# A change to a kernel

A Trainium2 kernel in raw Bass. Each change is traced through the code before it is run; then its result is given, and at the end why.

## The inputs

The reference program's inputs, by name, type and shape:

~~~text
x: float32 [6250, 64]
src: int32 [206250]
dst: int32 [206250]
edge_type_8: int32 [206250]
edge_weight: float32 [206250]
L0_gnn_conv_W: float32 [4, 64, 64]
L0_gnn_conv_b: float32 [4, 64]
L0_gnn_att_W: float32 [4, 1, 128]
L0_gnn_conv_nw: float32 [4, 64]
L0_gnn_conv_nb: float32 [4, 64]
L0_gnn_hid_W: float32 [4, 64, 64]
L0_gnn_hid_b: float32 [4, 64]
L0_gnn_hid_nw: float32 [4, 64]
L0_gnn_hid_nb: float32 [4, 64]
L1_gnn_head_w: float32 [64]
L1_gnn_head_b: float32 [1]
L1_gnn_tail_w: float32 [64]
L1_gnn_tail_b: float32 [1]
L1_gnn_rel_w: float32 [8]
L2_gnn_W1_root: float32 [64, 64]
L2_gnn_W1_rel: float32 [64, 64]
L2_gnn_b1: float32 [64]
L2_gnn_W2_root: float32 [64, 64]
L2_gnn_W2_rel: float32 [64, 64]
L2_gnn_b2: float32 [64]
~~~

## The kernel

This version passes the check below. Parts that the changes do not touch are left out, as marked.

~~~python
from contextlib import ExitStack
import concourse.bass as bass
from concourse import mybir
F32 = mybir.dt.float32
BF16 = mybir.dt.bfloat16
U8 = mybir.dt.uint8
FP8 = mybir.dt.float8e4
I32 = mybir.dt.int32
U16 = mybir.dt.uint16
ALU = mybir.AluOpType
ACT = mybir.ActivationFunctionType
AX = mybir.AxisListType.X
P = 128
N = 6250
F = 64
E = 206250
NB = -(-N // P)
# ... lines 18 to 22 left out
LAYERS = 4
# ... lines 24 to 28 left out
NBK = CH // PB
TC = 108
LO = 112
H1 = 7
H2 = 8
HI = H1 * H2
BELOW = -2.0 ** 126
MID = 40
# ... lines 37 to 40 left out
KCOL = -(-NREC // P)
NRB = 74
NDB = NRB // 2
# ... lines 44 to 46 left out
HS = P // HC
PART = 4
EVERY = PART // 4
# ... lines 50 to 56 left out
FMAX = 3.4028234e38
ONE_FP8 = 56.0
TOP = 87.0
CAP = 1.0e38
# ... lines 61 to 70 stand in the diff
assert LO + 2 * H2 == P and LO * HI == NP and PB * HI <= 512
assert NRB * P == E // KC + N and NDB % 2 == 1 and TF % CH == 0 and TF % TC == 0 and NCH % OR == 0
def gnn(nc, x_in, src, dst, etype, eweight, conv_W, conv_b, att_W, conv_nw, conv_nb, hid_W, hid_b, hid_nw, hid_nb,
        head_w, head_b, tail_w, tail_b, rel_w, W1_root, W1_rel, b1, W2_root, W2_rel, b2, out):
    with ExitStack() as ctx:
        def sb(name, shape, dt=F32):
            return ctx.enter_context(nc.sbuf_tensor(name, shape, dt))
        def sem(name):
            return ctx.enter_context(nc.semaphore(name))
# ... lines 80 to 101 left out
        X = sb("X", [P, NB, F])
        V = sb("V", [P, NB, F])
        arena = space[:, 0:19360]
        flats = space[:, 19360:22600].rearrange("p (a t) -> p a t", a=2)
        cont = space[:, 22600:24220]
# ... lines 107 to 113 stand in the diff
        ones_row = sb("ones_row", [1, P])
        starts = sb("starts", [P, NB], I32)
# ... lines 116 to 125 left out
        small = sb("small", [P, 6, NB])
# ... lines 127 to 132 left out
        norms = sb("norms", [P, 4, LAYERS, F])
        relw = sb("relw", [P, NTYPES])
        epsb = sb("epsb", [P, 2])
        attw = sb("attw", [F, LAYERS, 2])
        convw = sb("convw", [F, LAYERS, F + 1])
        hidw = sb("hidw", [F, LAYERS, F + 1])
# ... lines 139 to 145 stand in the diff
        prevf = sb("prevf", [P, 1])
        keyd = sb("keyd", [P, KCOL], I32)
# ... lines 148 to 160 left out
        VF = V[:, :, :].rearrange("p j f -> p (j f)")
# ... lines 162 to 165 left out
        def view(at, n, dt=F32):
            v = arena[:, at:at + n]
            return v if dt == F32 else v.bitcast(dt)
        at = 0
# ... lines 170 to 172 left out
        at = 4 * TF
# ... lines 174 to 182 left out
        xin = view(0, NB * F).rearrange("p (j f) -> p j f", f=F)
# ... lines 184 to 190 left out
        at = NP + WIN
        A = space[:, at:at + 4 * NB * P].rearrange("p (h a s) -> p h a s", h=2, s=2 * P); at += 4 * NB * P
# ... lines 193 to 208 left out
        at = NP + WIN
# ... lines 210 to 219 left out
        def share(at, n, dt=F32):
# ... lines 221 to 226 left out
        padi = share(8400, P, I32)[0:16, :]
# ... lines 228 to 232 left out
        at = 1920 + KCOL * NRB // 2
# ... lines 234 to 244 left out
        rec_lo, rec_hi = rec8[:, :, 0:KC], rec8[:, :, KC:2 * KC]
        rec_dst = recs.bitcast(U16).rearrange("p (b e) -> p b e", e=2 * KC)[:, :, KC:2 * KC]
# ... lines 247 to 254 stand in the diff
        rows_ready = sem("rows_ready")
        w_psum = sem("w_psum")
# ... lines 257 to 264 left out
        x_ready = sem("x_ready"); xt_psum = sem("xt_psum"); xt_copied = sem("xt_copied")
# ... lines 266 to 269 left out
        last_ready = sem("last_ready"); row_psum = sem("row_psum"); crow_ready = sem("crow_ready")
        col_psum = sem("col_psum")
# ... lines 272 to 285 stand in the diff
        half_moved = sem("half_moved"); weight_rows = [sem(f"weight_rows{q}") for q in range(NWT)]; wt_psum = sem("wt_psum"); wt_split = sem("wt_split")
        pair_rows = [sem("pair_rows0"), sem("pair_rows1")]; pair_psum = sem("pair_psum"); pair_step = sem("pair_step"); sums_stored = sem("sums_stored"); sums_gathered = sem("sums_gathered")
# ... lines 288 to 293 left out
        acc_zero = sem("acc_zero"); split_ready = sem("split_ready"); adj_loaded = [sem("adj_loaded0"), sem("adj_loaded1")]
        cast_act = sem("cast_act"); cast_dve = sem("cast_dve"); applied = sem("applied"); row_ready = sem("row_ready")
# ... lines 296 to 302 stand in the diff
            n = (NB - 1) * P
# ... lines 304 to 310 stand in the diff
                if k == 1:
                    for q in range(3):
                        sp.dma_start(pad[E + q * 370:E + q * 370 + 370].rearrange("(a b) -> a b", a=10), fill).then_inc(padded, 16)
                elif k == 3:
                    sp.dma_start(pad[E:EP].rearrange("(a b) -> a b", a=10), fill.bitcast(F32)).then_inc(padded, 16)
# ... lines 316 to 322 stand in the diff
                sp.dma_start(norms[:, i, :, :].rearrange("p l f -> p (l f)"),
# ... lines 324 to 329 stand in the diff
                sp.dma_start(convw[:, :, F], conv_b.rearrange("l o -> o l")).then_inc(loaded, 16)
                sp.dma_start(hidw[:, :, 0:F], hid_W.rearrange("l o f -> o l f")).then_inc(loaded, 16)
                sp.dma_start(hidw[:, :, F], hid_b.rearrange("l o -> o l")).then_inc(loaded, 16)
                for i, (r, rel, b) in enumerate([(W1_root, W1_rel, b1), (W2_root, W2_rel, b2)]):
                    sp.dma_start(rootw[:, i, :], r).then_inc(loaded, 16)
                    sp.dma_start(biases[:, i, :], b.partition_broadcast(P)).then_inc(loaded, 16)
                    sp.dma_start(relsw[:, i, :], rel).then_inc(loaded, 16)
                for i, (w, b) in enumerate([(head_w, head_b), (tail_w, tail_b)]):
                    sp.dma_start(uv[0:F, LAYERS, i:i + 1], w.unsqueeze(1)).then_inc(loaded, 16)
                    sp.dma_start(uv[F:F + 1, LAYERS, i:i + 1], b.unsqueeze(1)).then_inc(loaded, 16)
                sp.wait_ge(padded, 16 * 10)
                for tile, pad in ((srcFi, src_pad), (dstFi, dst_pad)):
                    sp.dma_start(tile, pad.rearrange("(p t) -> p t", t=TF)).then_inc(loaded, 16)
# ... lines 343 to 349 stand in the diff
                sp.dma_start(keyd[:, 0:whole_k], first_dst[0:whole_k * P, :].rearrange("(k q) a -> q (k a)", q=P)).then_inc(key_loaded, 16)
                sp.dma_start(keyd[0:NREC - whole_k * P, whole_k:KCOL], first_dst[whole_k * P:NREC, :]).then_inc(key_loaded, 16)
# ... lines 352 to 358 left out
            def digits_in(h, chunk):
                for k, (lo, hi) in enumerate(parts_of):
# ... lines 361 to 370 left out
            with sp.Fori(1, NCH // OR) as i:
# ... lines 372 to 435 left out
            whole, tail = node_dram(x_in)
            sp.wait_ge(xin_zero, 1)
            sp.dma_start(xin[:, 0:NB - 1, :], whole).then_inc(x_back, 16)
# ... lines 439 to 493 left out
            sp.dma_start(x_d.rearrange("(j p) f -> p j f", p=P), X[:, :, :]).then_inc(x_stored, 16)
# ... lines 495 to 498 left out
            sp.dma_start(V[:, :, :], x_d.rearrange("(j p) f -> p j f", p=P)).then_inc(x_back, 16)
# ... lines 500 to 502 left out
            whole, tail = node_dram(out)
            sp.dma_start(whole, X[:, 0:NB - 1, :]).then_inc(out_stored, 16)
            sp.dma_start(tail, X[0:LAST, NB - 1, :]).then_inc(out_stored, 16)
            sp.wait_ge(out_stored, 32)
        @block.gpsimd
        def _(pool):
# ... lines 509 to 520 left out
            nc.gpsimd.memset(xT[:, NP:], 0.0).then_inc(xt_init, 1)
            pool.wait_ge(xt_init, 1)
            nc.gpsimd.memset(xT[F:F + 1, :], 1.0).then_inc(xt_init, 1)
# ... lines 524 to 579 left out
            pool.wait_ge(summed, NDB)
            nc.gpsimd.memset(xT[F:P, :], 0.0).then_inc(acc_zero, 1)
            pool.wait_ge(mm_psum, NMG)
# ... lines 583 to 589 stand in the diff
            for g in range(4):
                act.wait_ge(bb_psum, g + 1)
                nc.scalar.copy(base_bc[:, g * (TT // 4):(g + 1) * (TT // 4)], pb[g][:, 0:TT // 4]).then_inc(bb_copied, 1)
            turned = [0]
            def copy_xt(lo, hi):
                for j in range(lo, hi, 4):
                    n = min(4, hi - j) * P
# ... lines 597 to 602 stand in the diff
            for j in range(NB):
                if j >= 1:
                    act.wait_ge(counted, j)
                nc.scalar.activation(signs, base_bc, ACT.Sign, bias=gath[:, j:j + 1], scale=-1.0,
                                     accum_out=small[:, 0, j:j + 1]).then_inc(counted, 1)
            act.wait_ge(rp_copied, 1)
            nc.scalar.dma_start(rowptr_d[0:NP].rearrange("(j p) -> j p", p=P), rowbox[0:NB, 0, :]).then_inc(rp_stored, 16)
            nc.scalar.dma_start(rowptr_d[NP:NP + 1].unsqueeze(0), ones_row[0:1, 0:1]).then_inc(rp_stored, 16)
# ... lines 611 to 615 left out
            def square(lo, hi):
                asked[0] += 1
                act.wait_ge(square_me, asked[0])
                nc.scalar.activation(SQ[:, lo:hi, :], V[:, lo:hi, :], ACT.Square, scale=DOWN ** 0.5).then_inc(squared, 1)
# ... lines 620 to 627 stand in the diff
            for k in range(LAYERS):
                act.wait_ge(logit_ready, k + 1)
# ... lines 630 to 638 left out
                for g, part in enumerate(PARTS):
                    square(*part)
                    if g:
                        square(*PARTS[g - 1])
# ... lines 643 to 655 stand in the diff
            nc.scalar.activation(peF, peF, ACT.Exp).then_inc(exp_ready, 1)
            def pair(n, i, h, unit=True, mix=True, put=True):
                D = i * 2 + (n * NDB + h)
                fixed = isinstance(i, int)
                for k in range(2 * GU):
                    b, c = k // GU, (k % GU) * UC
                    if unit:
                        u = i * (4 * GU) + (n * NDB * 2 * GU + h * 2 * GU + k + 1)
                        if n == 0:
# ... lines 665 to 667 left out
                            nc.scalar.copy(adj16[:, b, :, c:c + UC],
                                           psum[:, k % 2, 0:UC * NB].rearrange("p (s a) -> p a s", a=NB)).then_inc(adj_made, 1)
# ... lines 670 to 672 left out
                        nc.scalar.copy(A[:, h, :, b * P:(b + 1) * P].rearrange("p a (w s) -> p w a s", w=2)[:, :, :, c:c + UC],
                                       psum[:, 2 + 2 * (k % 2):4 + 2 * (k % 2), 0:UC * NB].rearrange("p w (s a) -> p w a s", a=NB)).then_inc(wgt_made, 1)
# ... lines 675 to 682 left out
            def weighted_sum(n):
                pair(n, 0, 0, mix=False, put=False)
                pair(n, 0, 1, put=False)
                with act.Fori(1, NDB // 2) as i:
# ... lines 687 to 718 left out
        def _(pe):
            pe.wait_ge(identz, 2)
            pe.wait_ge(loaded, 16 * NLOAD)
            for l in range(LAYERS):
                mm = nc.tensor.matmul(pb[4][0:F + 1, 2 * l:2 * l + 2], convw[:, l, :], attw[:, l, :], start=True, stop=True)
            for l in range(LAYERS):
                mm = nc.tensor.transpose(pb[5][0:F + 1, l * F:(l + 1) * F], hidw[:, l, :], ident[0:F, 0:F])
            for l in range(2):
                mm = nc.tensor.transpose(pb[5][0:F, (LAYERS + l) * F:(LAYERS + l + 1) * F], rootw[:, l, :], ident[0:F, 0:F])
            for l in range(2):
                mm = nc.tensor.transpose(pb[4][0:F, 128 + l * F:128 + (l + 1) * F], relsw[:, l, :], ident[0:F, 0:F])
            mm.then_inc(w_psum, 1)
            pe.wait_ge(low_ready, 1)
            for c in range(TF // TC):
                if c >= 2:
                    pe.wait_ge(low_copied, c - 1)
                nc.tensor.transpose(tb[c % 2][0:TC, 0:P], srcF[:, c * TC:(c + 1) * TC], ident[:, :]).then_inc(low_psum, 1)
# ... lines 736 to 740 left out
            turned = [0]
            def turn(lo, hi):
                for j0 in range(lo, hi, 4):
                    turned[0] += 1
                    if turned[0] > 2:
                        pe.wait_ge(xt_copied, turned[0] - 2)
                    for j in range(j0, min(j0 + 4, hi)):
                        mm = nc.tensor.transpose(tb[(turned[0] - 1) % 2][0:F, (j - j0) * P:(j - j0 + 1) * P], X[:, j, :], ident[:, :])
                    mm.then_inc(xt_psum, 1)
                pe.wait_ge(xt_copied, turned[0])
# ... lines 751 to 755 left out
            def scalars(k, lo=0, hi=NB):
                for j in range(blocks_in(lo) if lo else 0, blocks_in(hi)):
                    mm = nc.tensor.matmul(pb[5 if k else 0][:, 2 * j:2 * j + 2], xT[0:F + 1, j * LO:j * LO + P], uv[:, k, :],
                                          start=True, stop=True)
                if hi == NB:
                    mm.then_inc(pq_psum, 1)
            def part_products(k, g):
                lo, hi = PARTS[g]
# ... lines 764 to 771 stand in the diff
                done = 0
                for g in range(len(PARTS)):
                    if g == len(PARTS) - 1:
                        pe.wait_ge(x_ready, 2 * k + 2)
                    else:
                        done += 1
                        pe.wait_ge(part_ready, k * BY_PART + done)
                    turn(*PARTS[g])
                    part_products(k, g)
                    if g:
                        done += 1
                    if g and k < LAYERS - 1:
                        pe.wait_ge(part_ready, k * BY_PART + done)
                        turn(*PARTS[g - 1])
                        scalars(k + 1, *PARTS[g - 1])
                if k < LAYERS - 1:
                    pe.wait_ge(x_ready, 2 * k + 3)
                    turn(*PARTS[-1])
                    scalars(k + 1, *PARTS[-1])
            def chunk_from(rows, h):
                for b in range(NBK):
                    for t in range(PB):
                        c = (b * PB + t) * P
                        for r in range(3):
                            mm = nc.tensor.matmul(pb[(h % 2) * NBK + b][:, t * HI:(t + 1) * HI], rows[:, h, c:c + P].bitcast(FP8),
                                                  table[:, r, :], start=(r == 0), stop=(r == 2))
                mm.then_inc(pick_psum, 1)
            def first_pick():
# ... lines 800 to 805 left out
                for phase, (lo, hi) in enumerate(PHASES):
                    with pe.Fori(lo, hi) as i:
# ... lines 808 to 812 left out
                    if phase == 1:
                        pe.wait_ge(rp_ready, 2)
                        nc.tensor.transpose(tb[0][0:NB, 0:P], small[:, 2, :], ident[:, :]).then_inc(rp_psum, 1)
                        pe.wait_ge(rp_loaded, 32)
                        nc.tensor.transpose(tb[1][:, 0:NB], rowbox[0:NB, 1, :],
                                            ident[0:NB, 0:NB]).then_inc(en_psum, 1)
                        nc.tensor.transpose(tb[1][0:LO, P:P + HI], rowbox[0:HI, 2, 0:LO], ident[0:HI, 0:HI]).then_inc(en_psum, 1)
                        pe.wait_ge(last_ready, 1)
                        nc.tensor.transpose(tb[0][0:1, 0:P], lastc[:, :], ident[:, :]).then_inc(row_psum, 1)
                        pe.wait_ge(last_ready, 2)
                        nc.tensor.transpose(tb[0][0:1, 0:P], lastc[:, :], ident[:, :]).then_inc(row_psum, 1)
# ... lines 824 to 847 left out
            def carry_row(n):
                pe.wait_ge(last_ready, n + 3)
                nc.tensor.transpose(tb[0][0:1, 0:P], lastc[:, :], ident[:, :]).then_inc(row_psum, 1)
            def carry_column(n, back=0):
                pe.wait_ge(crow_ready, n + 1)
                nc.tensor.transpose(tb[1][:, 0:1], row_b[0:1, back:P + back], ident[0:1, 0:1]).then_inc(col_psum, 1)
# ... lines 854 to 856 left out
            def products(n):
                for g in range(NMG):
                    if g >= 6:
                        pe.wait_ge(mm_read, n * NMG + g - 5)
                    for j in range(8 * g, min(8 * g + 8, NB)):
                        o = pb[g % 6][:, (j - 8 * g) * F:(j - 8 * g + 1) * F]
                        mm = nc.tensor.matmul(o, xT[:, j * P:(j + 1) * P], bothT[:, n, :], start=True, stop=True)
                    mm.then_inc(mm_psum, 1)
            def slots():
                pe.wait_ge(key_onehot, 1)
                for k in range(KCOL):
                    mm = nc.tensor.matmul(pb[5][:, 0:NRB], keylo[:, k, :], keyhi[:, k, :], start=(k == 0), stop=(k == KCOL - 1))
# ... lines 869 to 874 left out
            def codes():
                pe.wait_ge(lo_rows, 1)
                pe.wait_ge(hi_rows, 1)
                for g in range(CODES):
# ... lines 879 to 881 left out
                    for q in range(8 * (g // 2), min(8 * (g // 2) + 8, NDB)):
                        mm = nc.tensor.transpose(pb[g % 4].bitcast(BF16)[:, (q % 8) * P:(q % 8 + 1) * P], row[:, q * P:(q + 1) * P], ident_bf[:, :])
                    mm.then_inc(code_psum, 1)
                pe.wait_ge(code_read, CODES)
            def weights():
                for q in range(NWT):
# ... lines 888 to 890 left out
                    for j in range(4 * q, min(4 * q + 4, NDB)):
                        mm = nc.tensor.transpose(pb[q % 4][:, (j - 4 * q) * P:(j - 4 * q + 1) * P], wrow[:, j * P:(j + 1) * P], ident[:, :])
# ... lines 893 to 918 left out
            def products_of_unit(n, i, h, k):
# ... lines 920 to 923 left out
                if n == 0:
# ... lines 925 to 928 left out
                    for c in range(UC):
                        col = (k % 2) * UC + c
                        mm = nc.tensor.matmul(psum[:, k % 2, c * NB:(c + 1) * NB], ohlo[:, ring, col // 2, :, col % 2],
# ... lines 932 to 937 left out
                for c in range(UC):
                    col = (k % 2) * UC + c
                    for r in range(3):
                        for w in range(2):
                            lo, hi = KC * w, KC * w + KC
                            mm = nc.tensor.matmul(psum[:, 2 + 2 * (k % 2) + w, c * NB:(c + 1) * NB], ohlo[lo:hi, ring, col // 2, :, col % 2],
                                                  ohw[lo:hi, ring, r, col // 2, :, col % 2], start=(r == 0), stop=(r == 2))
                mm.then_inc(wgt_psum, 1)
            def pair(n, i, h, unit=True, mix=True, put=True):
                D = i * 2 + (n * NDB + h)
                for k in range(2 * GU):
                    if unit:
                        products_of_unit(n, i, h, k)
                    if put and k == 2:
                        pe.wait_ge(slots_copied, D - 1)
                        pe.wait_ge(spot_ready, D - 1)
                        for b in range(2):
                            there = pb[7][:, (2 + b) * P:(3 + b) * P]
                            mm = nc.tensor.matmul(there[0:F, :], slots2[:, h, b, :], spot[:, h, b, :], start=True, stop=True)
                        mm.then_inc(spotted, 1)
                    if mix and k < MIXED:
# ... lines 959 to 964 left out
                        done = (k + 1) // EVERY * PART
                        for a in range(done - PART, min(done, NB)) if (k + 1) % EVERY == 0 else range(done, NB) if k == MIXED - 1 else ():
                            half = F * (a % 2)
                            mm = nc.tensor.matmul(pb[6][half:half + F, 0:2 * P], X[:, a, :], A[:, 1 - h, a, :], start=(a < 2), stop=(a >= NB - 2))
                        if k == MIXED - 1:
                            mm.then_inc(mixed, 1)
                    if mix and k == MIXED + 1:
# ... lines 972 to 974 left out
                        for b in range(2):
                            mm = nc.tensor.matmul(pb[7][:, b * F:(b + 1) * F], rowT[:, 1 - h, b * P:(b + 1) * P], fold[:, :], start=True, stop=True)
                        mm.then_inc(slot_rows, 1)
                    if n == 0 and k == MIXED + 1 and D + 2 < NDB:
                        turn_weights(D + 2)
            def turn_weights(d):
                pe.wait_ge(pair_rows[d % 2], 32 * (d // 2 + 1))
                nc.tensor.transpose(pb[6][:, (2 + d % 2) * P:(3 + d % 2) * P], w_pair[:, d % 2, :], ident[:, :]).then_inc(pair_psum, 1)
# ... lines 983 to 994 left out
            def block_step(n, q, r, before, load=True):
                if load:
# ... lines 997 to 1000 left out
                    for a in range(NB):
                        mm = nc.tensor.matmul(pb[r % 2][:, 0:3 * F].rearrange("p (k f) -> p k f", k=3), adjb[:, r % 2, a * P:(a + 1) * P],
                                              pieces[:, :, a * F:(a + 1) * F], start=(a == 0), stop=(a == NB - 1))
                    mm.then_inc(applied, 1)
# ... lines 1005 to 1011 left out
            def blocks(n):
# ... lines 1013 to 1015 left out
                with pe.Fori(1, NRB // 4) as q:
# ... lines 1017 to 1020 left out
            def acc_rows(n):
                pe.wait_ge(summed, (n + 1) * NDB)
                for g in range(NB // 7):
                    if g >= 6:
                        pe.wait_ge(at_read, n * (NB // 7) + g - 5)
                    for j in range(7):
                        mm = nc.tensor.transpose(pb[g % 6][:, j * F:(j + 1) * F], acc[0:F, (7 * g + j) * P:(7 * g + j + 1) * P],
                                                 ident[0:F, 0:F])
                    mm.then_inc(at_psum, 1)
# ... lines 1030 to 1040 left out
        def _(dve):
            count = [0]
            def link(ins):
# ... lines 1044 to 1052 stand in the diff
            link(nc.vector.memset(ones_row[:, :], 1.0))
            dve.wait_ge(consts, 3)
            nc.vector.tensor_scalar(ident[:, :], iota_row[:, 0:P], iota_col[:, 0:1], None, ALU.is_equal).then_inc(identz, 2)
            dve.wait_ge(loaded, 16 * NLOAD)
# ... lines 1057 to 1069 left out
            whole, tmp, tmq = dig
            link(nc.vector.tensor_scalar(whole, srcR, 0.25, 1.0 / LO, ALU.add, ALU.mult))
            link(nc.vector.tensor_copy(tmp.bitcast(I32), whole))
            link(nc.vector.tensor_copy(whole, tmp.bitcast(I32)))
            link(nc.vector.scalar_tensor_tensor(tmp, whole, -float(LO), srcR, ALU.mult, ALU.add))
# ... lines 1075 to 1077 left out
            link(nc.vector.tensor_tensor(whole, whole, tmq, ALU.subtract))
            link(nc.vector.tensor_copy(tmq.bitcast(I32), whole))
            link(nc.vector.tensor_scalar(whole.bitcast(I32), tmq.bitcast(I32), 3, None, ALU.logical_shift_right))
            nc.vector.tensor_copy(digits8[0:TC, 1, :], whole.bitcast(I32)).then_inc(digits_ready, 1)
# ... lines 1082 to 1124 left out
            def first_rows():
# ... lines 1126 to 1128 left out
                dve.wait_ge(padded, 160)
                nc.vector.tensor_copy(starts[:, :], small[:, 1, :]).then_inc(rp_ready, 1)
            def row_bounds():
# ... lines 1132 to 1141 left out
                nc.vector.tensor_copy(rowbox[0:NB, 0, :], tb[0][0:NB, 0:P]).then_inc(rp_copied, 1)
                dve.wait_ge(en_psum, 2)
                nc.vector.tensor_copy(heads_at[0:LO, :], tb[1][0:LO, P:P + HI]).then_inc(heads_found, 1)
# ... lines 1145 to 1148 left out
                link(nc.vector.tensor_copy(rowc[:, 0, :], tb[0][0:1, 0:P]))
# ... lines 1150 to 1155 left out
                link(nc.vector.tensor_scalar(rowc[:, 3, :], tb[0][0:1, 0:P], 1.0, CAP, ALU.subtract, ALU.mult))
            def first_pick():
# ... lines 1158 to 1165 left out
                for phase, (lo, hi) in enumerate(PHASES):
                    with dve.Fori(lo, hi) as i:
# ... lines 1168 to 1180 left out
            def bc(v, lo, hi):
                return v[:, lo:hi].unsqueeze(2).to_broadcast([P, hi - lo, F])
            scaled = [0]
            def ask():
# ... lines 1185 to 1210 stand in the diff
                link(nc.vector.tensor_scalar(small[:, 4, :], small[:, 4, :], 1.0 / F, None, ALU.mult))
                link(nc.vector.tensor_tensor(V[:, :, :], V[:, :, :], bc(small[:, 4, :], 0, NB), ALU.subtract))
                ask()
                scale_rows(0, NB)
                nc.vector.tensor_tensor(X[:, :, :], V[:, :, :], bc(small[:, 3, :], 0, NB), ALU.mult).then_inc(x_ready, 1)
# ... lines 1216 to 1220 left out
            def scan_carries(n, row, op0, op1, first, back=0):
                dve.wait_ge(row_psum, n + 3)
                link(nc.vector.tensor_copy(row_a[:, :], tb[0][0:1, 0:P]))
# ... lines 1224 to 1226 left out
            def scan_on(n, tile, data, factors, op0, op1, back=0):
                dve.wait_ge(col_psum, n + 1)
                link(nc.vector.tensor_copy(carry[:, :], tb[1][:, 0:1]))
# ... lines 1230 to 1234 left out
            def pick(k):
                table_of(k)
                base = k * NCH
                def two_picks(i):
# ... lines 1239 to 1246 stand in the diff
                scan_carries(2 * k, rowc[:, 0, :], ALU.mult, ALU.add, 0.0)
                two_picks(MID // 2 + 1)
                link(scan_on(2 * k, zF, zF, cont[:, :], ALU.mult, ALU.add))
                with dve.Fori(MID // 2 + 2, NCH // 2) as i:
                    two_picks(i)
# ... lines 1252 to 1255 left out
            def weights():
                for q in range(NWT):
                    cols = slice(4 * q * P, min(4 * q + 4, NDB) * P)
                    wide = cols.stop - cols.start
                    rest_of = w_left[:, q % 2, 0:wide]
                    dve.wait_ge(wt_psum, q + 1)
                    nc.vector.tensor_copy(rest_of, pb[q % 4][:, 0:wide]).then_inc(wt_split, 1)
# ... lines 1263 to 1268 left out
                    ins = nc.vector.tensor_tensor(parts[2], rest_of, parts[1], ALU.subtract)
                    if q == NWT - 1:
                        ins.then_inc(w_kept, 1)
                    else:
                        link(ins)
            def slots():
                dve.wait_ge(key_loaded, 32)
# ... lines 1276 to 1280 left out
                link(nc.vector.tensor_copy(ident_bf[:, :], ident[:, :]))
                link(nc.vector.tensor_tensor(fold[:, :], ident[:, 0:F], ident[:, F:P], ALU.add))
# ... lines 1283 to 1294 left out
                nc.vector.tensor_tensor(keyhi, keyb[:, 1, :].unsqueeze(2).to_broadcast([P, KCOL, NRB]),
                                        iota_bf[:, 0:NRB].unsqueeze(1).to_broadcast([P, KCOL, NRB]), ALU.is_equal).then_inc(key_onehot, 1)
                dve.wait_ge(key_psum, 1)
# ... lines 1298 to 1319 left out
            for k in range(LAYERS):
# ... lines 1321 to 1333 left out
                if k == 1:
# ... lines 1335 to 1337 left out
                    link(nc.vector.tensor_tensor(hi3, rec_dst, half_dst[:, :].unsqueeze(2).to_broadcast([P, NRB, KC]), ALU.not_equal))
                    nc.vector.scalar_tensor_tensor(hi3, hi3, NOROW, rec_hi, ALU.mult, ALU.add).then_inc(hi_rows, 1)
                if k == 2:
                    weights()
# ... lines 1342 to 1347 stand in the diff
                    n, r, x, v = gath[:, lo:hi], small[:, 5, lo:hi], X[:, lo:hi, :], V[:, lo:hi, :]
                    link(nc.vector.scalar_tensor_tensor(r, n, 0.0, n, ALU.is_equal, ALU.add))
                    link(nc.vector.tensor_scalar(r, r, LEAST, None, ALU.max))
                    link(nc.vector.reciprocal(r, r))
# ... lines 1352 to 1365 stand in the diff
                    convolved(g)
                    if g:
                        hidden(g - 1)
                    rmsnorm(k, 0, *PARTS[g])
                    if g:
                        rmsnorm(k, 2, *PARTS[g - 1])
# ... lines 1372 to 1378 stand in the diff
            dve.wait_ge(x_back, 48)
            link(nc.vector.tensor_tensor(peF, peF, zF, ALU.add))
# ... lines 1381 to 1394 left out
            def twice(n):
                link(nc.vector.tensor_copy(digits, iota_bf[:, :].unsqueeze(2).to_broadcast([P, P, 2])))
                link(nc.vector.memset(acc, 0.0))
            def onehots_of_step(n, i, h, t):
                done = i * (2 * HS) + (n * NDB * HS + h * HS + t)
                ring = t % 2
                def pairs_of(v, wide):
                    return v.rearrange("p (s e) -> p s e", e=2).unsqueeze(2).to_broadcast([P, UC, wide, 2])
                def table(wide):
                    return digits[:, 0:wide, :].unsqueeze(1).to_broadcast([P, UC, wide, 2])
# ... lines 1405 to 1410 left out
                dve.wait_ge(hi_made, done + 1)
# ... lines 1412 to 1433 left out
            def pair(n, i, h, bases, unit=True, mix=True, put=True, more=True):
                D = i * 2 + (n * NDB + h)
                for t in range(HS):
# ... lines 1437 to 1440 left out
                    if put and t == 2:
                        dve.wait_ge(spotted, D - 1)
                        for b in range(2):
                            win = acc[0:F, bass.ds(bases[2 * h + b], P)]
                            ins = nc.vector.tensor_tensor(win, pb[7][0:F, (2 + b) * P:(3 + b) * P], win, ALU.add)
                            if b == 0:
                                ins.then_inc(half_summed, 1)
                                dve.wait_ge(half_summed, D - 1)
                            else:
                                ins.then_inc(summed, 1)
                    if mix and t == 5:
                        for b in range(2):
                            block = bass.ds(i * 4 + (2 * h - 2 + b), 1) if not isinstance(i, int) else slice(4 * i + 2 * h - 2 + b, 4 * i + 2 * h - 1 + b)
                            ins = nc.vector.tensor_scalar(spot[:, 1 - h, b, :], iota_row[:, :], slot_rel[:, block], None, ALU.is_equal)
                        ins.then_inc(spot_ready, 1)
# ... lines 1456 to 1576 left out
~~~

## The check

Each version is built for the chip and then run in the instruction-level simulator with its race detector on. The run must end, and the outputs must be finite and agree with the reference within bounds. A version can fail by a data race, a semaphore race, a deadlock, NaN or inf, wrong values, a read of memory that it has not written, or a refusal by the build. The simulator fills memory that was never written with NaN and refuses most reads of bytes that still belong to an earlier tile. The race detector takes semaphore waits and drains, with what follows from them, as order. Queue order serves between TensorE's matmuls and transposes, except in the row-tile case below; on another engine it does not order a compute instruction's write after an earlier compute instruction's read, whatever the distance. It also counts as data races, when nothing orders them, two engines on one PSUM bank and 32-partition quadrant, reads included; two matmuls from different row tiles of one tiling mode into one bank and quadrant; and two Pool instructions in which different Q7 cores both read or both write the same 16 partitions, the cores being counted from each operand's start partition. A wait on an engine's compute instruction covers its earlier compute instructions. Most reads of SBUF or PSUM bytes last written under another tensor's name are refused, padding included.

## Change 1, to the kernel above

~~~diff
--- before.py
+++ after.py
@@ -61,10 +61,12 @@
 SATURATED = 6.0e37
 LEAST = 1.0e-37
 TINY = 1.1754944e-38
-ROOF = 3.0e19
+BIG = 1.0e37
 EPS = 1e-5
 ALL = [(0, NB)]
-PARTS = [(0, 14), (14, 28), (28, 40), (40, NB)]
+PARTS = [(0, 10), (10, 20), (20, 30), (30, 39), (39, 45), (45, NB)]
+WIDE = 10
+LATE = 8
 BY_PART = 2 * len(PARTS) - 2
 FAR = 1000000
 DOWN = 2.0 ** -20
@@ -107,7 +109,9 @@
         reset = space[:, 24220:25840]
         U = space[:, 25840:34988]
         xT = space[:, 34988:34988 + NP + WIN]
-        ident = sb("ident", [P, P])
+        ident_hid = sb("ident_hid", [P, LAYERS + 2, F])
+        ident = ident_hid[:, 0:2, :].rearrange("p a f -> p (a f)")
+        hidT = ident_hid[0:F + 1, 2:LAYERS + 2, :]
         iota_row = sb("iota_row", [P, WIN])
         iota_col = sb("iota_col", [P, 1])
         node_id = sb("node_id", [P, NB])
@@ -139,7 +143,7 @@
         rootw = sb("rootw", [F, 2, F])
         relsw = sb("relsw", [F, 2, F])
         uv = sb("uv", [F + 1, LAYERS + 1, 2])
-        hidT = sb("hidT", [F + 1, LAYERS, F])
+        normT = sb("normT", [F, 4, LAYERS])
         bothT = sb("bothT", [P, 2, F])
         biases = sb("biases", [P, 2, F])
         prevc = sb("prevc", [P, 1], I32)
@@ -247,8 +251,11 @@
         psum = ctx.enter_context(nc.psum_tensor("psum", [P, 8, 512], F32))
         pb = [psum[:, i, :] for i in range(8)]
         tb = [pb[6], pb[7]]
+        def products_of(g):
+            lo, hi = PARTS[g]
+            return psum[:, 0:5, :].rearrange("p b (j x) -> p (b j) x", x=P)[:, WIDE * (g % 2):WIDE * (g % 2) + hi - lo, :]
         thirds = [psum[:, i, 0:3 * F].rearrange("p (k f) -> p f k", k=3) for i in range(2)]
-        memz = sem("memz"); padz = sem("padz"); padded = sem("padded"); loaded = sem("loaded")
+        memz = sem("memz"); padded = sem("padded"); loaded = sem("loaded")
         consts = sem("consts"); identz = sem("identz")
         low_ready = sem("low_ready"); low_psum = sem("low_psum"); low_copied = sem("low_copied")
         low_stored = sem("low_stored")
@@ -272,14 +279,14 @@
         logit_ready = sem("logit_ready"); exp_ready = sem("exp_ready")
         scan_ready = sem("scan_ready"); scan_stored = sem("scan_stored"); ends_gathered = [sem(f"ends_gathered{g}") for g in range(len(PARTS))]
         var_ready = sem("var_ready"); std_ready = sem("std_ready")
-        mm_psum = sem("mm_psum"); mm_read = sem("mm_read"); part_ready = sem("part_ready"); part_psum = sem("part_psum"); part_read = sem("part_read"); xin_zero = sem("xin_zero")
+        mm_psum = sem("mm_psum"); mm_read = sem("mm_read"); part_ready = sem("part_ready"); part_psum = sem("part_psum"); part_relu = sem("part_relu"); part_read = sem("part_read"); xin_zero = sem("xin_zero")
         x_stored = sem("x_stored")
         rel_w_ready = sem("rel_w_ready"); x_back = sem("x_back")
         square_me = sem("square_me"); squared = sem("squared"); next_ready = sem("next_ready"); next_loaded = sem("next_loaded"); half_ready = sem("half_ready"); counted = sem("counted"); pe_ok = sem("pe_ok"); sp_ok = sem("sp_ok"); digits_ready = sem("digits_ready")
         out_stored = sem("out_stored"); link_done = sem("link_done")
         at_psum = sem("at_psum"); at_read = sem("at_read")
         enc_ready = sem("enc_ready"); enc_stored = sem("enc_stored"); rec_stored = sem("rec_stored")
-        keyz = sem("keyz"); key_loaded = sem("key_loaded"); key_onehot = sem("key_onehot"); key_psum = sem("key_psum")
+        key_loaded = sem("key_loaded"); key_onehot = sem("key_onehot"); key_psum = sem("key_psum")
         key_present = sem("key_present"); run_psum = sem("run_psum"); slot_ready = sem("slot_ready"); slot_psum = sem("slot_psum")
         rec_rows = sem("rec_rows"); lo_rows = sem("lo_rows"); hi_rows = sem("hi_rows")
         code_psum = sem("code_psum"); code_read = sem("code_read")
@@ -296,7 +303,7 @@
         place_ready = sem("place_ready"); placed = sem("placed"); merged = sem("merged")
         NXG = -(-NB // 4)
         NMG = -(-NB // 8)
-        NLOAD = 28
+        NLOAD = 32
         ENDS_PER = 16 * HI
         block = ctx.enter_context(nc.Block())
         def node_dram(a):
@@ -304,7 +311,7 @@
             return a[0:n, :].rearrange("(j p) f -> p j f", p=P), a[n:N, :]
         @block.sync
         def _(sp):
-            sp.wait_ge(padz, 2)
+            sp.wait_ge(memz, 2)
             for k, (pad, full) in enumerate(pads):
                 sp.dma_start(pad[0:E].rearrange("(a b) -> a b", a=125), full.rearrange("(a b) -> a b", a=125)).then_inc(padded, 16)
                 fill = padi[0:10, 0:111] if k != 1 else starts[0:10, 0:37]
@@ -316,7 +323,7 @@
                 else:
                     sp.dma_start(pad[E:EP].rearrange("(a b) -> a b", a=10), fill).then_inc(padded, 16)
             whole, tail = node_dram(x_in)
-            sp.wait_ge(memz, 3)
+            sp.wait_ge(memz, 6)
             sp.dma_start(X[:, 0:NB - 1, :], whole).then_inc(loaded, 16)
             sp.dma_start(X[0:LAST, NB - 1, :], tail).then_inc(loaded, 16)
             for i, a in enumerate([conv_nw, conv_nb, hid_nw, hid_nb]):
@@ -324,6 +331,8 @@
                              a.rearrange("l f -> (l f)").partition_broadcast(P)).then_inc(loaded, 16)
             sp.dma_start(relw[:, :], rel_w.partition_broadcast(P)).then_inc(loaded, 16)
             with nc.allow_non_contiguous_dma(reason="columns of a few words"):
+                for i, a in enumerate([conv_nw, conv_nb, hid_nw, hid_nb]):
+                    sp.dma_start(normT[:, i, :], a.rearrange("l f -> f l")).then_inc(loaded, 16)
                 for l in range(LAYERS):
                     sp.dma_start(attw[:, l, :], att_W[l, 0, :].rearrange("(h o) -> o h", h=2)).then_inc(loaded, 16)
                 sp.dma_start(convw[:, :, 0:F], conv_W.rearrange("l o f -> o l f")).then_inc(loaded, 16)
@@ -343,7 +352,7 @@
                 sp.dma_start(prevc[1:P, :], dst_pad.rearrange("(p t) -> p t", t=TF)[0:P - 1, TF - 1:TF]).then_inc(loaded, 16)
             with nc.allow_non_contiguous_dma(reason="the first edge of every tile"):
                 sp.dma_start(base_i, dst_pad[0:TT * P].rearrange("(t e) -> t e", e=P)[:, 0:1].rearrange("t a -> a t")).then_inc(tile_row, 16)
-            sp.wait_ge(keyz, 1)
+            sp.wait_ge(memz, 3)
             with nc.allow_non_contiguous_dma(reason="the first edge of every chunk"):
                 whole_k = NREC // P
                 first_dst = dst_pad.rearrange("(c e) -> c e", e=KC)[:, 0:1]
@@ -583,7 +592,7 @@
             nc.gpsimd.memset(xT[F:P, :], 0.0).then_inc(acc_zero, 1)
         @block.scalar
         def _(act):
-            act.wait_ge(memz, 3)
+            act.wait_ge(memz, 6)
             for c in range(TF // TC):
                 act.wait_ge(low_psum, c + 1)
                 nc.scalar.copy(srcR[:, c * P:(c + 1) * P], tb[c % 2][0:TC, 0:P]).then_inc(low_copied, 1)
@@ -597,6 +606,13 @@
                     turned[0] += 1
                     act.wait_ge(xt_psum, turned[0])
                     nc.scalar.copy(xT[0:F, j * P:j * P + n], tb[(turned[0] - 1) % 2][0:F, 0:n]).then_inc(xt_copied, 1)
+            def normed_xt(k, which, lo, hi):
+                for j in range(lo, hi, 4):
+                    n = min(4, hi - j) * P
+                    turned[0] += 1
+                    act.wait_ge(xt_psum, turned[0])
+                    nc.scalar.activation(xT[0:F, j * P:j * P + n], tb[(turned[0] - 1) % 2][0:F, 0:n], ACT.Identity,
+                                         bias=normT[:, which + 1, k:k + 1], scale=normT[:, which, k:k + 1]).then_inc(xt_copied, 1)
             copy_xt(0, NB)
             act.wait_ge(half_ready, 1)
             act.wait_ge(bb_copied, 4)
@@ -620,8 +636,7 @@
             def root(lo, hi):
                 rooted[0] += 1
                 act.wait_ge(var_ready, rooted[0])
-                nc.scalar.activation(small[:, 1, lo:hi], small[:, 0, lo:hi], ACT.Sqrt, bias=epsb[:, 0:1],
-                                     scale=1.0 / F).then_inc(std_ready, 1)
+                nc.scalar.activation(small[:, 1, lo:hi], small[:, 4, lo:hi], ACT.Sqrt, scale=1.0 / F).then_inc(std_ready, 1)
             def root_all():
                 square(0, NB)
                 root(0, NB)
@@ -643,13 +658,15 @@
                     root(*part)
                     if g:
                         root(*PARTS[g - 1])
-                    copy_xt(*part)
+                    normed_xt(k, 0, *part)
+                    act.wait_ge(part_psum, k * len(PARTS) + g + 1)
+                    nc.scalar.activation(V[:, part[0]:part[1], :], products_of(g)[:, :, F:P], ACT.Relu).then_inc(part_relu, 1)
                     if g and k < LAYERS - 1:
-                        copy_xt(*PARTS[g - 1])
+                        normed_xt(k, 2, *PARTS[g - 1])
                 square(*PARTS[-1])
                 root(*PARTS[-1])
                 if k < LAYERS - 1:
-                    copy_xt(*PARTS[-1])
+                    normed_xt(k, 2, *PARTS[-1])
             root_all()
             copy_xt(0, NB)
             act.wait_ge(logit_ready, LAYERS + 1)
@@ -764,8 +781,8 @@
                 if g >= 2:
                     pe.wait_ge(part_read, k * len(PARTS) + g - 1)
                 for j in range(lo, hi):
-                    at = 2 * (g % 2) + (j - lo) // 8
-                    mm = nc.tensor.matmul(pb[at][:, (j - lo) % 8 * F:((j - lo) % 8 + 1) * F], xT[0:F + 1, j * P:(j + 1) * P], hidT[:, k, :],
+                    at = WIDE * (g % 2) + j - lo
+                    mm = nc.tensor.matmul(pb[at // 4][:, at % 4 * P:(at % 4 + 1) * P], xT[0:F + 1, j * P:(j + 1) * P], ident_hid[0:F + 1, 0:3 + k:2 + k, :],
                                           start=True, stop=True)
                 mm.then_inc(part_psum, 1)
             def tail_of_layer(k):
@@ -1044,9 +1061,9 @@
                 count[0] += 1
                 ins.then_inc(link_done, 1)
                 dve.wait_ge(link_done, count[0])
-            nc.vector.memset(padi[:, :], 0).then_inc(padz, 1)
-            nc.vector.memset(starts[:, :], FAR).then_inc(padz, 1)
-            nc.vector.memset(keyd[:, :], FAR).then_inc(keyz, 1)
+            nc.vector.memset(padi[:, :], 0).then_inc(memz, 1)
+            nc.vector.memset(starts[:, :], FAR).then_inc(memz, 1)
+            nc.vector.memset(keyd[:, :], FAR).then_inc(memz, 1)
             nc.vector.memset(X[:, NB - 1, :], 0.0).then_inc(memz, 1)
             nc.vector.memset(prevc[:, :], -1).then_inc(memz, 1)
             nc.vector.memset(epsb[:, 0:1], EPS * DOWN).then_inc(memz, 1)
@@ -1185,26 +1202,27 @@
                 nc.vector.memset(row_a[:, 0:1], 0.0).then_inc(square_me, 1)
             def scale_rows(lo, hi):
                 scaled[0] += 1
-                total, root, fits, inv = (small[:, r, lo:hi] for r in range(4))
+                total, root, fits, inv, whole = (small[:, r, lo:hi] for r in range(5))
                 dve.wait_ge(squared, scaled[0])
                 link(nc.vector.tensor_reduce(total, SQ[:, lo:hi, :], AX, ALU.add))
-                nc.vector.tensor_scalar(fits, total, FMAX * DOWN, None, ALU.is_le).then_inc(var_ready, 1)
+                nc.vector.tensor_scalar(whole, total, BIG, F * EPS * DOWN, ALU.min, ALU.add).then_inc(var_ready, 1)
+                link(nc.vector.tensor_scalar(fits, total, FMAX * DOWN, DOWN ** 0.5, ALU.is_le, ALU.mult))
                 dve.wait_ge(std_ready, scaled[0])
                 link(nc.vector.reciprocal(inv, root))
-                link(nc.vector.tensor_scalar(total, total, 1.0 / F, EPS * DOWN, ALU.mult, ALU.add))
-                link(nc.vector.tensor_tensor(total, total, inv, ALU.mult))
-                link(nc.vector.tensor_tensor(total, total, inv, ALU.mult))
-                link(nc.vector.tensor_scalar(total, total, -0.5, 1.5, ALU.mult, ALU.add))
-                link(nc.vector.tensor_tensor(inv, inv, total, ALU.mult))
-                link(nc.vector.scalar_tensor_tensor(inv, inv, DOWN ** 0.5, fits, ALU.mult, ALU.mult))
+                link(nc.vector.scalar_tensor_tensor(root, inv, -0.5 / F, inv, ALU.mult, ALU.mult))
+                link(nc.vector.tensor_tensor(root, root, whole, ALU.mult))
+                link(nc.vector.scalar_tensor_tensor(inv, root, 1.5, inv, ALU.add, ALU.mult))
+                link(nc.vector.tensor_tensor(inv, inv, fits, ALU.mult))
+            def scales(l, which, lo=0, hi=NB):
+                return norms[:, which, l, :].unsqueeze(1).to_broadcast([P, hi - lo, F])
             def rmsnorm(l, which, lo, hi):
                 scale_rows(lo, hi)
-                w = norms[:, which, l, :].unsqueeze(1).to_broadcast([P, hi - lo, F])
-                b = norms[:, which + 1, l, :].unsqueeze(1).to_broadcast([P, hi - lo, F])
                 v = V[:, lo:hi, :]
-                link(nc.vector.tensor_tensor(v, v, bc(small[:, 3, :], lo, hi), ALU.mult))
-                link(nc.vector.tensor_tensor(v, v, w, ALU.mult))
-                ins = nc.vector.tensor_tensor(X[:, lo:hi, :], v, b, ALU.add)
+                if which == 2 and l == LAYERS - 1:
+                    link(nc.vector.tensor_tensor(v, v, bc(small[:, 3, :], lo, hi), ALU.mult))
+                    ins = nc.vector.tensor_tensor(X[:, lo:hi, :], v, scales(l, 2, lo, hi), ALU.mult)
+                else:
+                    ins = nc.vector.tensor_tensor(X[:, lo:hi, :], v, bc(small[:, 3, :], lo, hi), ALU.mult)
                 ins.then_inc(x_ready if hi == NB else part_ready, 1)
             def layernorm():
                 link(nc.vector.tensor_reduce(small[:, 4, :], V[:, :, :], AX, ALU.add))
@@ -1239,8 +1257,14 @@
                     for h in range(2):
                         dve.wait_ge(pick_psum, i * 2 + (base + h + 1))
                         pick_of(slice((2 * i + h) * CH, (2 * i + h + 1) * CH) if isinstance(i, int) else bass.ds(i * (2 * CH) + h * CH, CH), h)
-                with dve.Fori(0, MID // 2) as i:
+                late = LATE if k < LAYERS else 0
+                with dve.Fori(0, MID // 2 - late) as i:
                     two_picks(i)
+                for j in range(late):
+                    two_picks(MID // 2 - late + j)
+                    x = X[:, j // 2 * NB * 2 // LATE:(j // 2 + 1) * NB * 2 // LATE, :]
+                    wide = scales(k - 1, 2 + j % 2, j // 2 * NB * 2 // LATE, (j // 2 + 1) * NB * 2 // LATE)
+                    link(nc.vector.tensor_tensor(x, x, wide, ALU.add if j % 2 else ALU.mult))
                 dve.wait_ge(heads_loaded, 16 * (k + 2))
                 scan_rows(zF, cont[:, :], ALU.mult, ALU.add, 0.0)
                 two_picks(MID // 2)
@@ -1342,6 +1366,8 @@
                 if k == 3:
                     nc.vector.memset(xin[:, NB - 1, :], 0.0).then_inc(xin_zero, 1)
                     relations()
+                    dve.wait_ge(x_back, 32)
+                    link(nc.vector.tensor_tensor(xin, xin, scales(k, 3), ALU.add))
                 def convolved(g):
                     lo, hi = PARTS[g]
                     dve.wait_ge(ends_gathered[g], 16 * (hi - lo) * (k + 1))
@@ -1352,14 +1378,13 @@
                     link(nc.vector.scalar_tensor_tensor(r, n, SATURATED, r, ALU.is_lt, ALU.mult))
                     link(nc.vector.tensor_tensor(v, x, bc(small[:, 5, :], lo, hi), ALU.mult))
                     link(nc.vector.scalar_tensor_tensor(v, v, 0.0, x, ALU.max, ALU.add))
-                    link(nc.vector.tensor_scalar(v, v, ROOF, None, ALU.min))
                     ask()
                 def hidden(g):
                     lo, hi = PARTS[g]
                     done = k * len(PARTS) + g + 1
-                    dve.wait_ge(part_psum, done)
-                    p = psum[:, 2 * (g % 2):2 * (g % 2) + 2, :].rearrange("p b x -> p (b x)")[:, 0:(hi - lo) * F].rearrange("p (j f) -> p j f", f=F)
-                    nc.vector.scalar_tensor_tensor(V[:, lo:hi, :], p, 0.0, X[:, lo:hi, :], ALU.max, ALU.add).then_inc(part_read, 1)
+                    dve.wait_ge(part_relu, done)
+                    p = products_of(g)
+                    nc.vector.tensor_tensor(V[:, lo:hi, :], V[:, lo:hi, :], p[:, :, 0:F], ALU.add).then_inc(part_read, 1)
                     dve.wait_ge(part_read, done)
                     ask()
                 for g in range(len(PARTS)):
@@ -1372,7 +1397,6 @@
                 hidden(len(PARTS) - 1)
                 rmsnorm(k, 2, *PARTS[-1])
             dve.wait_ge(x_ready, 2 * LAYERS + 1)
-            dve.wait_ge(x_back, 32)
             link(nc.vector.tensor_tensor(V[:, :, :], xin, X[:, :, :], ALU.add))
             layernorm()
             pick(LAYERS)
~~~

### Trace

1. Hunks in order.
- Constants: `ROOF` becomes `BIG`; `PARTS` has six ranges; `WIDE` and `LATE` are new; `BY_PART` becomes 10.
- Buffers: `ident` and `hidT` become views of `ident_hid` [P,6,F]; `normT` [F,4,LAYERS] is new.
- PSUM: `products_of(g)` is a view of banks 0 to 4.
- Semaphores: `padz` and `keyz` merge into `memz`; `part_relu` is new; `NLOAD` is 32.
- SP: the waits on `memz` become 2, 6 and 3; four DMAs fill `normT`.
- ACT: `normed_xt` is new, `root` reads `small[:,4]` with no bias, and a Relu goes from PSUM to V.
- PE: `part_products` writes 128 columns per block.
- DVE: new `scale_rows`, `rmsnorm` without affine, late affine in `pick`, early `xin` add, `ROOF` clamp removed, new `hidden`.

2. `memz`. The DVE increments follow in order: padi 1, starts 2, keyd 3, X 4, prevc 5, epsb 6. SP waits for 2 (padi, starts), then 6 (X, prevc), then 3 (keyd). ACT waits for 6. All increments come from one engine in order, and a wait covers earlier ones. Could some wait pass early? Value 2 needs exactly the first two. Closed.

3. `NLOAD`. The loop over four norms adds four `loaded` increments of 16, and 28+4=32. Each destination `normT[:, i, :]` is [64,4] and the source is `f l`, inside the non-contiguous allowance. ACT reads `normT` only after `xt_psum`, which PE raises after `pe.wait_ge(loaded, 16 * NLOAD)`. Ordered.

4. `ident_hid`. It takes 6*64*4 = 1536 bytes, equal to 512 for ident plus 1024 for hidT, so `normT` adds 64 bytes per partition. The slice `0:3+k:2+k` gives indices 0 and 2+k: k=0 gives 0,2; k=3 gives 0,5. Index 0 is columns 0..63 of the identity; index 2+k is layer k of hidT. On rows 0..64, row 64 of the identity's first half is zero, so the ones row adds nothing there and adds the bias in the other half. Columns 0..63 return the affine X, columns 64..127 the hidden product. Both are written under the name `ident_hid`. The output is flat 128 columns and the operand 2x64: equal element counts. The Trainium skill does not require equal ranks, and nothing printed does.

5. Banks. Sizes are 10,10,10,9,6,4. Even g uses blocks 0..9 (banks 0,1 and half of 2); odd g uses 10..19 (the rest of 2, then 3,4). Bank 2 is shared. The Trainium skill's PSUM page says two engines on one bank and quadrant collide even at disjoint columns. Can PE write part 1 in bank 2 while part 0 is read? PE enters `part_products(1)` after `part_ready` of `rmsnorm(k, 0, *PARTS[1])`. DVE runs `hidden(0)` before that, with `dve.wait_ge(part_read, done)`, and `hidden(0)` itself waited on `part_relu`, so ACT's read is also over. The same order holds at g=2..5, the last through `x_ready`. While ACT reads part g, DVE's following work is `rmsnorm` and `convolved`, with no PSUM, and PE's is banks 5, 6, 7. No bank conflict.

6. First write of bank 0 in the next layer's pick. PE has waited for `x_ready` 2k+3, which is after the last `hidden`. After layer 3, picks wait for layernorm's table. Bank 4 is newly used; PE products follow DVE's pick reads through `part_ready`. The unseen users of bank 4 cannot be judged.

7. Counts. `part_ready` per layer: `rmsnorm(0,g)` for g=0..4 and `rmsnorm(2,g)` for g=0..4, total 10. PE's `done` runs 1; 2,3; 4,5; 6,7; 8,9; then 10 at g=5. DVE emits in that order. `part_psum`, `part_relu` and `part_read` each rise 6 per layer.

8. Deadlock at g=1? ACT: square(1), square(0), root(1), root(0), `normed_xt` of part 1, wait `part_psum`, Relu, `normed_xt` of part 0. DVE: convolved(1), hidden(0), both rmsnorms. hidden(0) needs Relu 0, which ACT finished in its g=0 trip before square(0). For root(0), DVE raises `var_ready` with no need of ACT's later items. PE turns part 1, multiplies, then turns part 0. The chunks are 4,4,2 on both engines. At the last part, hidden(5) follows Relu 5, then square and root. No cycle.

9. V hazards. ACT's Relu overwrites V[part] after its own square read it and after DVE's `X = V*inv` read it. Queue order does not serve here, but `squared` to DVE, then `part_ready` or `x_ready`, PE, `part_psum` forms a chain. Closed. `hidden` takes one PSUM input, so it is legal for VectorE.

10. `scale_rows`. `whole` = min(total,BIG)+F*eps*DOWN; ACT gives sqrt(whole/F). Then -0.5/F*inv*inv*whole+1.5, times inv, is the Newton step. `fits` carries DOWN**0.5. DVE rewrites `root` only after `std_ready`; ACT rewrites it after a later `var_ready`. `fits` and ACT touch different rows. The link after `fits` also covers the unlinked `whole`. Row 4 holds layernorm's mean until the linked subtraction, before `scale_rows`. Closed.

11. The `ROOF` removal. Can V go non-finite? r is at most 1/LEAST = 1e37, so a moderate x gives finite V; the square may be inf, total inf, `whole` 1e37, `fits` 0, inv 0, and V*0 = 0. At BIG, inv is about 2.5e-18 and inv*inv*0.5/64 about 5e-38, above TINY. So an inf would be confined to SQ and total. An x above about 34 with n near LEAST would overflow V itself and give NaN; this needs extreme data, and a small risk stays.

12. Affine in `xT`. `normed_xt` uses `normT[:, which]` as scale and `which+1` as bias: 0,1 for conv and 2,3 for hid, both [64,1] on partitions 0..63. The ones row F is not written. ACT rewriting part g's columns for `which=2` follows the turn of that part, later on PE than the products that read them. Ordered through `xt_psum`.

13. Late affine in `pick(k)`. Fori covers 0..11, then 12..19, then 20 as before: each pick once. Slices are 0,12,24,36,49, multiply then add on each, all linked, with layer k-1. PE's turns and DVE's unlinked X writes are earlier than `pick_psum`, which `two_picks` waits for. convolved reads X after the pick. Layer 0 is presumably served by `first_pick`; the calling line is left out. For `pick(LAYERS)`, `late` is 0.

14. Layer 3 end. X omits the bias, and `xin` receives `scales(3, 3)` after `x_back` 32, which are its two DMAs. SP needs only `xin_zero` at that point, incremented before the wait. Could SP hold earlier items that need later DVE work? Those lines are left out; the scan work of pick(3) on DVE is already issued. Then `xin + X` has the bias once.

15. The riskiest new access is the shared bank 2, closed by `hidden(g - 1)` standing before `rmsnorm(k, 0, *PARTS[g])`. The remaining doubts include the operand ranks, the unseen users of bank 4, the unseen SP order and extreme values; none of them is shown to fail. The forecast is a pass.

Verdict before the run: it passes the check (chance of passing: 77 in 100).

### Result

The version produced NaN or inf.

~~~text
NonfiniteError: dt.float32@V_set:[[3136, 128], [1, 640]]_acted has 167 nonfinite elements, 0.203857421875%
~~~

## Trying a fix

The message finds 167 nonfinite elements on an activation touching V, 128 partitions by 640 elements: a ten-block part. Square reads such a part. `convolved` multiplies x by r, which may reach 1/LEAST = 1e37, and Square forms (V * 2**-10)**2, which overflows fp32 once V passes about 1.9e22. The change deleted the `ROOF` minimum before `ask()`; with it one square is at most about 8.6e32. Step 11 foresaw infinite squares but took them as harmless because `whole` and `fits` tame the total; the check rejects them at the activation, before any such masking. A repair must bound V before Square. Clamping in `convolved` does so and leaves the new `scale_rows` intact; clamping total comes too late. `hidden` adds products of normalised rows and needs no clamp.

~~~diff
--- before.py
+++ after.py
@@ -63,4 +63,5 @@
 TINY = 1.1754944e-38
 BIG = 1.0e37
+ROOF = 3.0e19
 EPS = 1e-5
 ALL = [(0, NB)]
@@ -1379,4 +1380,5 @@
                     link(nc.vector.tensor_tensor(v, x, bc(small[:, 5, :], lo, hi), ALU.mult))
                     link(nc.vector.scalar_tensor_tensor(v, v, 0.0, x, ALU.max, ALU.add))
+                    link(nc.vector.tensor_scalar(v, v, ROOF, None, ALU.min))
                     ask()
                 def hidden(g):
~~~

With V at most 3e19, 64 squares total at most about 5.5e34, so neither SQ nor the sum overflows, while one clamped element still exceeds FMAX*DOWN and makes `fits` zero as before. The linked clamp finishes before `ask()`, takes no memory and alters no hand-counted semaphore. The remaining risk is a second fault hidden behind this stop: the late affine, the shared bank 2 or the early `xin` addition, each resting partly on left-out lines. Chance of passing: 85 in 100.

The patched version passed the check.

The run confirms that bounding `V` before Square removes the overflow, and that no hidden fault in the change stops this check; the patched version was not run on a chip. The patch stops the overflow before the Square and adds no cross-engine order. For a finite `V` it mainly quiets the check: by the code both versions give zeros for a row with such a square. It gives up one part of the change, the removal of the `ROOF` clamp, and keeps the rest. The late affine, shared bank 2 and early `xin` addition were run only together with it.

## Why change 1 failed

The check lists NaN or inf as a failure, and the message names a working buffer, not an output. So an infinity in an intermediate result can end the run even where a later instruction would mask it.

Before the change, the minimum with `ROOF` stood between the reciprocal and the Square.

By the code, an infinite `total` becomes `BIG` in `whole`, `fits` is 0, and a finite `V` gives zeros. At the cap `total` also exceeds `FMAX * DOWN`, about 3.2e32, giving zeros too. So likely only the checker objects; not run on a chip.

The trace in hindsight. Step 11 went wrong. It wrote "the square may be inf, total inf", and then closed the point because "an inf would be confined to SQ and total". It assumed that an infinity masked by `fits` is allowed. The check does not limit its NaN or inf rule to the outputs, and the patched version, with the clamp back and the rest of the change kept, passed.

The step kept its remaining risk for an overflow of `V` itself, needing `x` above about 34. By the arithmetic alone, the minimum with `ROOF` in the passing kernel and in the patched version cuts such an infinite `V` to 3e19, and without the clamp an infinite `V` times 0 gives NaN. The message shows nonfinite results of the Square of `V`, and the clamp stops them. Its arithmetic for `BIG` (2.5e-18 and 5e-38) recounts correctly. Step 15 then listed "extreme values" only as a doubt and named bank 2 as the riskiest access.

To carry over. When a change removes a clamp ahead of a square and relies on a later minimum or mask, compute the largest intermediate: under a check that refuses inf on the way, the masked infinity still fails.
